# A change to a kernel

A Trainium2 kernel in raw Bass. Each change is traced through the code before it is run; then its result is given, and at the end why.

## The inputs

From the reference program:

~~~python
kernel_name = 'mk_adaln_ffn_d2_seqx_r4_91ae7b'
~~~

The reference program's inputs, by name, type and shape:

~~~text
x: float32 [32, 64, 1024]
cond_128: float32 [32, 128]
fside_S_0: float32 [64]
L0_cond_weight: float32 [64, 16, 9]
L0_cond_c_weight: float32 [64, 128]
L0_ffn_W: float32 [1024, 1024]
L0_ffn_b: float32 [1024]
L0_ffn_A: float32 [64, 1024]
L0_ffn_B: float32 [1024, 64]
L0_ffn_gate_w: float32 [4, 1024]
L0_ffn_gate_b: float32 [4]
L1_cond_W0: float32 [128, 128]
L1_cond_b0: float32 [128]
L1_cond_W1: float32 [128, 128]
L1_cond_b1: float32 [128]
L1_cond_W2: float32 [128, 8]
L1_cond_b2: float32 [8]
L1_cond_weight: float32 [8, 64, 64, 1]
L1_cond_bias_k: float32 [8, 64]
L1_ffn_W_base: float32 [1024, 1024]
L1_ffn_b_base: float32 [1024]
L1_ffn_W_router: float32 [8, 1024]
L1_ffn_b_router: float32 [8]
L1_ffn_lora_A: float32 [8, 1024, 16]
L1_ffn_lora_B: float32 [8, 16, 1024]
~~~

## The kernel

This version passes the check below. Parts that the changes do not touch are left out, as marked.

~~~python
from contextlib import ExitStack
import numpy as np
import concourse.bass as bass
from concourse import mybir
F32 = mybir.dt.float32
F32R = mybir.dt.float32r
ALU = mybir.AluOpType
ACT = mybir.ActivationFunctionType
AX_X = mybir.AxisListType.X
P = 128
NB, CH, D = 32, 64, 1024
TILES = NB * CH // P
PAIRS = TILES // 2
NCH = D // P
HK = NCH // 2
BANK = 512
GROUPS, TAPS, PAD = 4, 9, 4
GC = CH // GROUPS
POS = P // GC
QB = D // POS
QX = QB + 1
# ... lines 22 to 29 left out
W0COLS, W1COLS = D + HID0, D + HID1
FULL = 2
HALF = (432, 464)
PLAIN = (W0COLS - 2 * HALF[0], W1COLS - 2 * HALF[1])
REST = (D - 2 * HALF[0], D - 2 * HALF[1])
HMAX, PMAX = max(HALF), max(PLAIN)
A11, A12, A21, A22 = range(4)
S1, S2, S3, S4 = range(4)
B11, T3, B21, B22, T1, T2, T4 = range(7)
B12 = T3
SLOTS = 7
P1, P2, P3, P4, P5, P6, P7 = range(7)
SUMS_AT = (T1, T3, T4, T2)
T_AT = {i: SUMS_AT.index(i) for i in SUMS_AT}
KMIX = 8
# ... lines 45 to 51 stand in the diff
PK_B0 = PK_W2 + KMIX
PACK = PK_B0 + 2
RW_FS = 0
RW_GB = RW_FS + CH
RW_B2 = RW_GB + len(RANKS)
RW_RB = RW_B2 + KMIX
ROW = RW_RB + EXP
FR_C = ROW
FR_CW = FR_C + NB
FR_TAPS = FR_CW + CH
FRONT = FR_TAPS + GROUPS * 2 * P
AGG_PAIR, PREP_FIRST, PREP_LAST = 2, 3, 6
def layer(g):
    return g // PAIRS
def build(nc, x, xblk, front, wcat0, bcat0, bias0, wcat1, bcat1, b_base, pack, mixw, bias_k, out):
    x_t = x.rearrange("(t n) c h -> t (n c) h", n=2)
    out_t = out.rearrange("(t n) c h -> t (n c) h", n=2)
# ... lines 69 to 75 left out
    with ExitStack() as ctx:
# ... lines 77 to 80 left out
        def sem(name):
            return ctx.enter_context(nc.semaphore(name))
        with (nc.sbuf_tensor("wb_raw", [P, SLOTS, HK, HMAX], F32) as wb_raw,
              nc.sbuf_tensor("wp_raw", [P, NCH, PMAX], F32) as wp_raw,
              nc.sbuf_tensor("lb_raw", [P, D], F32) as lb_raw):
# ... lines 86 to 92 left out
        a_hi = sb("a_hi", [P, 4, HK, P], F32R)
        a_lo = sb("a_lo", [P, 4, HK, P], F32R)
        mixed = sb("mixed", [P, 4, HK, P])
        xs = [sb("xs0", [P, D]), sb("xs1", [P, D])]
        blk = [sb("blk0", [P, 2 * GROUPS * QX]), sb("blk1", [P, 2 * GROUPS * QX])]
        first_in = sb("first_in", [P, FRONT])
        rw = first_in[:, 0:ROW]
        filt = first_in[:, FR_TAPS:FRONT].rearrange("p (g c) -> p g c", g=GROUPS)
        ctx_row = sb("ctx_row", [P, 2, P])
        agg = sb("agg", [P, 2, P])
        u_sb = sb("u_sb", [P, 2, P])
# ... lines 104 to 112 left out
        ones = sb("ones", [P, P])
# ... lines 114 to 129 left out
        with nc.sbuf_tensor("w_raw", [P, NCH, W0COLS], F32) as w_raw:
# ... lines 131 to 133 left out
        with nc.sbuf_tensor("praw", [P, 4, HMAX], F32) as praw:
            pass
        prep_lo = sb("prep_lo", [P, 4, HMAX], F32R)
        with nc.sbuf_tensor("kernels_sb", [P, TILES * P], F32) as kernels_sb:
            pass
        prep_hi = sb("prep_hi", [P, 4, HMAX], F32R)
# ... lines 140 to 145 stand in the diff
        ctx_loaded, agg_loaded = sem("ctx_loaded"), sem("agg_loaded")
        blk_loaded = [sem("blk_loaded0"), sem("blk_loaded1")]
        x_loaded = [sem(f"x_loaded{q}") for q in range(4)]
        x_stored = [sem(f"x_stored{q}") for q in range(4)]
        slot_loaded = [sem(f"slot_loaded{i}") for i in range(SLOTS)]
        wp_loaded, lb_loaded = sem("wp_loaded"), sem("lb_loaded")
# ... lines 152 to 158 left out
        ahi_done = [sem(f"ahi_done{i}") for i in range(4)]
        alo_done = [sem(f"alo_done{i}") for i in range(4)]
# ... lines 161 to 169 left out
        mix_done, sum_done = sem("mix_done"), sem("sum_done")
# ... lines 171 to 173 left out
        c11_done, c12_done, c21_done, c22_done = sem("c11_done"), sem("c12_done"), sem("c21_done"), sem("c22_done")
        q_done = [sem("q0_done"), sem("q1_done")]
        took_p1, took_p5, took_u2, took_w = sem("took_p1"), sem("took_p5"), sem("took_u2"), sem("took_w")
        fin11, fin12, fin21, fin22 = sem("fin11"), sem("fin12"), sem("fin21"), sem("fin22")
        finq = [sem("finq0"), sem("finq1")]
        x_biased = [sem(f"x_biased{q}") for q in range(4)]
# ... lines 180 to 186 stand in the diff
        att_diag_done = sem("att_diag_done")
        agg_mm, agg_zero, agg_read = sem("agg_mm"), sem("agg_zero"), sem("agg_read")
        aggb_mm, aggb_copied = sem("aggb_mm"), sem("aggb_copied")
        block = ctx.enter_context(nc.Block())
        LAST = 2 * PAIRS - 1
        GATE0, GATE1 = 7, 6
        N_CONSTS = 9 + EXP
        CONVS = 2 * TILES
        def hi(part):
            return part.bitcast(F32)
        def region(q, l):
            return q // 2, *((0, HALF[l]) if q % 2 == 0 else (HALF[l], D))
        def slot_b(part, i, l):
            return part[:, i, :, 0:HALF[l]]
        def raw_block(kc, i):
            h = HALF[0]
# ... lines 203 to 227 left out
        def _(sp):
            def load_blocks(T):
                if T < TILES:
                    sp.dma_start(blk[T % 2][:, :], xblk[T]).then_inc(blk_loaded[T % 2], 16)
                elif T < 2 * TILES:
                    sp.dma_start(blk[T % 2][:, 0:D], x1_t[T - TILES]).then_inc(blk_loaded[T % 2], 16)
            def load_rows(g):
                if g <= LAST:
                    l = layer(g)
                    src = (ctx_d, aggb_d)[l].rearrange("(g n) c -> g (n c)", n=4)[g - PAIRS * l]
                    sp.dma_start(ctx_row[:, :, :].rearrange("p t c -> p (t c)"),
                                 src.partition_broadcast(P)).then_inc(ctx_loaded, 16)
            def load_agg(g):
                if PAIRS <= g <= LAST:
# ... lines 242 to 245 left out
            def load_x(q, g):
                l = layer(g)
                s, a, b = region(q, l)
                sp.dma_start(xs[s][:, a:b], (x_t, x1_t)[l][2 * (g - PAIRS * l) + s][:, a:b]).then_inc(x_loaded[q], 16)
            def store_x(q, g):
                l = layer(g)
                s, a, b = region(q, l)
                sp.dma_start((x1_t, out_t)[l][2 * (g - PAIRS * l) + s][:, a:b], xs[s][:, a:b]).then_inc(x_stored[q], 16)
# ... lines 254 to 259 stand in the diff
            for k in range(4, NCH):
                load_w(k)
            sp.dma_start(pk[:, :], pack).then_inc(s_mlp, 16)
            sp.dma_start(bias_raw[BIAS_HI:ROWS0, :], bias0).then_inc(s_bias0, 16)
            sp.dma_start(xs[1][:, :], bcat0).then_inc(s_lb, 16)
            load_x(0, 0)
# ... lines 266 to 272 stand in the diff
            load_rows(1)
            load_blocks(3)
            sp.wait_ge(bias_split, 1)
# ... lines 276 to 280 left out
            store_x(0, 0)
            sp.wait_ge(fin12, 1)
            sp.wait_ge(finq[0], 1)
            store_x(1, 0)
# ... lines 285 to 290 left out
            sp.wait_ge(mix_done, 6)
            load_blocks(4)
            sp.wait_ge(mix_done, 8)
# ... lines 294 to 306 left out
            for g in range(1, LAST + 1):
# ... lines 308 to 313 left out
                if g > 1:
# ... lines 315 to 317 left out
                    sp.wait_ge(fin12, g)
# ... lines 319 to 327 left out
                if g < LAST:
                    sp.wait_ge(mix_done, 2 * (2 * g + 2) + 2)
# ... lines 330 to 335 left out
                if g < LAST:
                    sp.wait_ge(mix_done, 2 * (2 * g + 3) + 2)
# ... lines 338 to 344 left out
                store_x(2, g)
                stored(2, g)
                if g < LAST and not turns:
                    load_x(2, g + 1)
            sp.wait_ge(fin22, LAST + 1)
            sp.wait_ge(finq[1], LAST + 1)
# ... lines 351 to 359 stand in the diff
            pool.memset(ident[:, :], 0.0).then_inc(consts, 1)
            pool.wait_ge(consts, 2)
            pool.affine_select(out=ident[:, :], in_=ident[:, :], compare_op=ALU.not_equal, fill=1.0, base=0,
                               pattern=[[-1, P]], channel_multiplier=1).then_inc(consts, 1)
            pool.affine_select(out=diag[:, :], in_=ones[:, 0:2 * OQ], compare_op=ALU.is_ge, fill=0.0, base=0,
# ... lines 365 to 372 left out
            pool.memset(hi(ut_lo[RANK:P, :, :]), 0.0).then_inc(consts, 1)
            pool.wait_ge(consts, N_CONSTS - 2)
            pool.memset(hi(ut_lo[BIAS_HI:BIAS_HI + 1, :, :]), 1.0).then_inc(consts, 1)
            pool.wait_ge(consts, N_CONSTS - 1)
            pool.memset(hi(ut_lo[BIAS_LO:BIAS_LO + 1, :, :]), 1.0).then_inc(consts, 1)
            pool.wait_ge(consts, N_CONSTS)
            def sums(g):
                n = 4 * (g - FULL)
                pool.wait_ge(alo_done[A21], g + 1)
                pool.wait_ge(alo_done[A22], g + 1)
                pool.tensor_tensor(mixed[:, A22, :, :], mixed[:, A21, :, :], mixed[:, A22, :, :], ALU.add).then_inc(s_sum, 1)
                pool.wait_ge(alo_done[A11], g + 1)
                pool.wait_ge(s_sum, n + 1)
                pool.tensor_tensor(mixed[:, A21, :, :], mixed[:, A11, :, :], mixed[:, A21, :, :], ALU.subtract).then_inc(s_sum, 1)
                pool.wait_ge(s_sum, n + 2)
                pool.tensor_tensor(mixed[:, A11, :, :], mixed[:, A22, :, :], mixed[:, A11, :, :], ALU.subtract).then_inc(s_sum, 1)
                pool.wait_ge(alo_done[A12], g + 1)
                pool.wait_ge(s_sum, n + 3)
                pool.tensor_tensor(mixed[:, A12, :, :], mixed[:, A12, :, :], mixed[:, A11, :, :], ALU.subtract).then_inc(s_sum, 1)
            def prep(g):
# ... lines 393 to 395 left out
                pool.tensor_tensor(prep_block(0), prep_block(1), prep_block(0), ALU.subtract).then_inc(prep_sum, 1)
                pool.tensor_tensor(prep_block(1), prep_block(3), prep_block(1), ALU.subtract).then_inc(prep_sum, 1)
                pool.wait_ge(prep_sum, n + 2)
                pool.tensor_tensor(prep_block(3), prep_block(3), prep_block(0), ALU.subtract).then_inc(prep_sum, 1)
                pool.wait_ge(prep_sum, n + 3)
                pool.tensor_tensor(prep_block(2), prep_block(2), prep_block(3), ALU.subtract).then_inc(prep_sum, 1)
            def add_base(q, g):
                if PAIRS <= g <= LAST:
                    s, a, b = region(q, 1)
                    pool.wait_ge(x_loaded[q], 16 * (g + 1))
                    pool.tensor_tensor(xs[s][:, a:b], xs[s][:, a:b], bbase[:, a:b], ALU.add).then_inc(x_biased[q], 1)
            pool.wait_ge(tlo_done[T2], HK)
# ... lines 408 to 425 left out
        def _(act):
            def split_w(k):
                i = (B11, B21)[k // HK]
                h = HALF[0]
                act.wait_ge(w_loaded[k], 16)
                act.copy(wb_hi[:, i:i + 2, k % HK, 0:h],
                         w_raw[:, k, 0:2 * h].rearrange("p (i c) -> p i c", i=2)).then_inc(whi_done, 1)
                act.copy(wp_hi[:, k, 0:PLAIN[0]], w_raw[:, k, 2 * h:]).then_inc(whi_done, 1)
            T_MADE = {T1: 1, T3: 2, T2: 3, T4: 4}
            def split_t(i, kc):
                act.wait_ge(t_sum, 4 * kc + T_MADE[i])
                act.copy(wb_hi[:, i, kc, 0:HALF[0]], raw_block(kc, T_AT[i])).then_inc(thi_done[i], 1)
# ... lines 438 to 441 left out
            def split_a(op, g):
                T = 2 * g + op // 2
                if layer(g) == 0:
                    act.wait_ge(sum_done, 2 * T + 2)
                else:
                    act.wait_ge(sum_done, 2 * T + 1 + op % 2)
                a_free(act, op, g)
                act.copy(a_hi[:, op, :, :], mixed[:, op, :, :]).then_inc(ahi_done[op], 1)
            S_AT = {S1: A22, S2: A11, S3: A21, S4: A12}
            S_USER = {S1: P5, S2: P6, S3: P7, S4: P3}
            def split_s(i, g):
# ... lines 453 to 458 left out
                act.copy(s_hi[:, i, :, :], mixed[:, S_AT[i], :, :]).then_inc(shi_done[i], 1)
            def split_ut(T):
                s, g = T % 2, T // 2
                act.wait_ge(ut_done, T + 1)
                if g > 0:
                    act.wait_ge((c12_done, c22_done)[s], g)
# ... lines 465 to 472 left out
            def prep_load(g):
                if g > PREP_FIRST:
                    act.wait_ge(prep_stored, 32 * (g - PREP_FIRST))
                kc = g - PREP_FIRST
                for n in range(2):
                    act.dma_start(praw[:, 2 * n:2 * n + 2, :].rearrange("p b c -> p (b c)"),
                                  wcat1[:, kc + HK * n, 0:2 * HMAX]).then_inc(prep_raw, 16)
# ... lines 480 to 488 left out
            def prep_store(g):
                kc = g - PREP_FIRST
                act.wait_ge(plo_done, 4 * (kc + 1))
                for dst, part in zip(ts_d, (prep_hi, prep_lo)):
                    act.dma_start(dst[:, :, kc, :].rearrange("s p c -> p s c"), hi(part[:, :, :])).then_inc(prep_stored, 16)
            def place_kernels(half):
# ... lines 495 to 497 left out
                dst = kernels_sb[:, :].rearrange("p (t n o) -> p t n o", t=TILES, n=2)
                for n in range(2):
                    rows_ = slice(CH * n, CH * n + CH)
                    act.copy(dst[rows_, :, n, CH // 2 * half:CH // 2 * (half + 1)], src[rows_]).then_inc(agg_read, 1)
            def load_slot(i, product):
                act.wait_ge(p_done[product], made(PAIRS - 1))
                if i in SUMS_AT:
                    act.wait_ge(prep_stored, 32 * (PREP_LAST - PREP_FIRST + 1))
                    for src, part in zip(ts_d, (wb_hi, wb_lo)):
                        act.dma_start(hi(slot_b(part, i, 1)), src[SUMS_AT.index(i)]).then_inc(slot_loaded[i], 16)
                else:
                    first = HK * (i in (B21, B22))
                    at = HALF[1] * (i == B22)
                    act.dma_start(slot_b(wb_raw, i, 1), wcat1[:, first:first + HK, at:at + HALF[1]]).then_inc(slot_loaded[i], 16)
# ... lines 512 to 516 left out
                act.wait_ge(wp_loaded, 16)
                for n in range(2):
                    act.copy(plain_part(wp_hi, n), plain_part(wp_raw, n)).then_inc(plain_hi, 1)
            def split_rank():
# ... lines 521 to 527 stand in the diff
            act.wait_ge(sum_done, 1)
# ... lines 529 to 536 stand in the diff
            act.wait_ge(s_lb, 16)
            act.copy(lb_hi[:, :], xs[1][:, :]).then_inc(lbhi_done, 1)
            act.wait_ge(s_bias0, 16)
# ... lines 540 to 549 left out
            split_a(A11, 1)
            split_a(A12, 1)
# ... lines 552 to 570 left out
            split_a(A22, 2)
            for i in S_ORDER:
                split_s(i, FULL)
            for g in range(FULL, LAST + 1):
                prepares = PREP_FIRST <= g <= PREP_LAST
                if g > FULL:
                    split_s(S2, g)
                    split_s(S4, g)
# ... lines 579 to 583 left out
                if g == PAIRS - 1:
                    act.wait_ge(pl_done, 2 * PAIRS)
                    act.dma_start(wp_raw[:, :, 0:PLAIN[1]], wcat1[:, :, 2 * HALF[1]:]).then_inc(wp_loaded, 16)
# ... lines 587 to 592 stand in the diff
                if prepares:
                    prep_split(0, g)
                    prep_split(1, g)
                if g == PAIRS - 1:
                    load_slot(B21, P2)
                if g < LAST:
                    split_a(A12, g + 1)
# ... lines 600 to 603 left out
                if g == PAIRS - 1:
                    split_plain()
                    load_slot(T4, P4)
                    split_slot(B11)
# ... lines 608 to 613 stand in the diff
                    prep_store(g)
                if g < LAST:
                    split_a(A21, g + 1)
                if g == AGG_PAIR:
# ... lines 618 to 634 stand in the diff
            def split_w_main(k):
                i = (B11, B21)[k // HK]
                h = HALF[0]
                dve.wait_ge(whi_done, 2 * k + 1)
                dve.tensor_tensor(wb_lo[:, i:i + 2, k % HK, 0:h], w_raw[:, k, 0:2 * h].rearrange("p (i c) -> p i c", i=2),
                                  hi(wb_hi[:, i:i + 2, k % HK, 0:h]), ALU.subtract).then_inc(wlo_done, 1)
            def split_w_plain(k):
                dve.wait_ge(whi_done, 2 * k + 2)
                dve.tensor_tensor(wp_lo[:, k, 0:PLAIN[0]], w_raw[:, k, 2 * HALF[0]:],
                                  hi(wp_hi[:, k, 0:PLAIN[0]]), ALU.subtract).then_inc(wlo_done, 1)
            def split_w(k):
                split_w_main(k)
                split_w_plain(k)
            def split_t(i, kc):
                dve.wait_ge(thi_done[i], kc + 1)
                dve.tensor_tensor(wb_lo[:, i, kc, 0:HALF[0]], raw_block(kc, T_AT[i]), hi(wb_hi[:, i, kc, 0:HALF[0]]),
                                  ALU.subtract).then_inc(tlo_done[i], 1)
            def t_sums(kc):
                dve.tensor_tensor(raw_block(kc, 0), raw_block(kc, 1), raw_block(kc, 0), ALU.subtract).then_inc(t_sum, 1)
                dve.tensor_tensor(raw_block(kc, 1), raw_block(kc, 3), raw_block(kc, 1), ALU.subtract).then_inc(t_sum, 1)
                dve.wait_ge(t_sum, 4 * kc + 1)
                dve.tensor_tensor(raw_block(kc, 3), raw_block(kc, 3), raw_block(kc, 0), ALU.subtract).then_inc(t_sum, 1)
                dve.wait_ge(t_sum, 4 * kc + 3)
                dve.tensor_tensor(raw_block(kc, 2), raw_block(kc, 2), raw_block(kc, 3), ALU.subtract).then_inc(t_sum, 1)
            def first_sums():
                dve.tensor_tensor(mixed[:, A22, :, :], mixed[:, A21, :, :], mixed[:, A22, :, :], ALU.add).then_inc(s_sum, 1)
                dve.tensor_tensor(mixed[:, A21, :, :], mixed[:, A11, :, :], mixed[:, A21, :, :], ALU.subtract).then_inc(s_sum, 1)
                dve.wait_ge(s_sum, 1)
                dve.tensor_tensor(mixed[:, A11, :, :], mixed[:, A22, :, :], mixed[:, A11, :, :], ALU.subtract).then_inc(s_sum, 1)
                dve.wait_ge(s_sum, 3)
                dve.tensor_tensor(mixed[:, A12, :, :], mixed[:, A12, :, :], mixed[:, A11, :, :], ALU.subtract).then_inc(s_sum, 1)
            def prep_split(b, g):
# ... lines 667 to 669 left out
                dve.tensor_tensor(prep_lo[:, b, :], prep_block(b), hi(prep_hi[:, b, :]), ALU.subtract).then_inc(plo_done, 1)
            def split_slot(i, n):
                dve.wait_ge(slot_hi[i], n + 1)
                dve.tensor_tensor(slot_part(wb_lo, i, n), slot_part(wb_raw, i, n), hi(slot_part(wb_hi, i, n)),
                                  ALU.subtract).then_inc(slot_lo[i], 1)
            def split_plain():
                for n in range(2):
                    dve.wait_ge(plain_hi, n + 1)
                    dve.tensor_tensor(plain_part(wp_lo, n), plain_part(wp_raw, n), hi(plain_part(wp_hi, n)),
                                      ALU.subtract).then_inc(plain_lo, 1)
            def split_rank():
                for n in range(2):
                    dve.wait_ge(rank_hi, n + 1)
                    dve.tensor_tensor(rank_part(lb_lo, n), rank_part(lb_raw, n), hi(rank_part(lb_hi, n)),
                                      ALU.subtract).then_inc(rank_lo, 1)
# ... lines 685 to 690 left out
            def sum_mix(T, n):
                s, g = T % 2, T // 2
                if 1 <= g <= FULL:
                    dve.wait_ge(alo_done[2 * s], g)
                    dve.wait_ge(alo_done[2 * s + 1], g)
                elif g > FULL:
                    for i in ((S2, S4), (S1, S3))[s]:
                        dve.wait_ge(slo_done[i], made(g - 1))
                if g > 0:
                    dve.wait_ge(ctx_loaded, 16 * g)
                dve.wait_ge(mix_done, 2 * T + n + 1)
                src = mix_bank(T, n)
                if T < TILES:
                    row = ctx_row[:, s:s + 1, CH * n:CH * n + CH].to_broadcast([P, POS, CH])
                    dst = mixed[:, 2 * s:2 * s + 2, :, CH * n:CH * n + CH].rearrange("p q a c -> p (q a) c")
                    dve.tensor_tensor(dst, src[:, :].rearrange("p (a c) -> p a c", c=CH), row, ALU.add).then_inc(sum_done, 1)
                else:
                    row = ctx_row[:, s:s + 1, :].to_broadcast([P, HK, P])
                    dve.tensor_tensor(mixed[:, 2 * s + n, :, :], src[:, :].rearrange("p (a c) -> p a c", c=P), row,
                                      ALU.add).then_inc(sum_done, 1)
            def split_a(op, g):
                dve.wait_ge(ahi_done[op], g + 1)
                dve.tensor_tensor(a_lo[:, op, :, :], mixed[:, op, :, :], hi(a_hi[:, op, :, :]),
                                  ALU.subtract).then_inc(alo_done[op], 1)
            S_AT = {S1: A22, S2: A11, S3: A21, S4: A12}
            def split_s(i, g):
                dve.wait_ge(shi_done[i], made(g))
                dve.tensor_tensor(s_lo[:, i, :, :], mixed[:, S_AT[i], :, :], hi(s_hi[:, i, :, :]),
                                  ALU.subtract).then_inc(slo_done[i], 1)
            def split_ut(T):
# ... lines 721 to 723 left out
                if T < TILES:
                    dve.tensor_tensor(ut_hi[RANK:P, s, :], src[RANK:P, :], hi(ut_hi[RANK:P, s, :]),
                                      ALU.subtract).then_inc(utlo_done, 1)
                else:
                    dve.tensor_tensor(ut_lo[:, s, :], src, hi(ut_hi[:, s, :]), ALU.subtract).then_inc(utlo_done, 1)
            def gate0(T):
# ... lines 730 to 741 left out
                dve.tensor_scalar(st[:, 0:1], pm[:, 3:4], -1.0, None, ALU.mult).then_inc(gate_max, 1)
# ... lines 743 to 749 left out
                for j, r in enumerate(RANKS):
                    dve.tensor_scalar(u_sb[:, s, :].rearrange("p (d r) -> p d r", d=2)[:, :, r0:r],
                                      hid[:, r0:r].unsqueeze(1).to_broadcast([P, 2, r - r0]),
                                      kw[:, j:j + 1], None, ALU.mult).then_inc(gated, 1)
                    r0 = r
            def gate1(T):
# ... lines 756 to 772 left out
                dve.tensor_tensor(u_sb[:, s, :].rearrange("p (e r) -> p e r", r=ER),
                                  hid[:, 0:P].rearrange("p (e r) -> p e r", r=ER),
                                  sc[:, :].unsqueeze(2).to_broadcast([P, EXP, ER]), ALU.mult).then_inc(gated, 4)
# ... lines 776 to 780 left out
            def take(src, q, g, done):
                l = layer(g)
                s, a, _ = region(q, l)
                b = a + HALF[l]
                if l == 0:
                    dve.wait_ge(x_loaded[q], 16 * (g + 1))
                else:
                    dve.wait_ge(x_biased[q], g - PAIRS + 1)
                dve.tensor_tensor(xs[s][:, a:b], src[:, 0:HALF[l]], xs[s][:, a:b], ALU.add).then_inc(done, 1)
            def take_plain(s, g):
# ... lines 791 to 794 left out
                else:
                    dve.wait_ge(x_biased[q], g - PAIRS + 1)
                dve.wait_ge(q_done[s], g + 1)
# ... lines 798 to 830 stand in the diff
            split_a(A21, 0)
            split_a(A22, 0)
            dve.wait_ge(consts, N_CONSTS)
            gate0(0)
            dve.wait_ge(lbhi_done, 1)
            dve.tensor_tensor(lb_lo[0:RANK, :], xs[1][0:RANK, :], hi(lb_hi[0:RANK, :]), ALU.subtract).then_inc(lblo_done, 1)
            dve.wait_ge(lbhi_done, 2)
            dve.tensor_tensor(lb_lo[BIAS_LO:ROWS0, :], bias_raw[BIAS_LO:ROWS0, :], hi(lb_lo[BIAS_LO:ROWS0, :]),
                              ALU.subtract).then_inc(bias_split, 1)
            dve.wait_ge(mlp_mm, 3)
            dve.tensor_tensor(att[:, 0, :], b_m[0:NB, 2 * NB:2 * NB + KMIX], rw[0:NB, RW_B2:RW_B2 + KMIX],
                              ALU.add).then_inc(att_op, 1)
# ... lines 843 to 845 left out
            dve.tensor_scalar(stat[:, 1:2], stat[:, 0:1], -1.0, None, ALU.mult).then_inc(att_op, 1)
# ... lines 847 to 849 left out
            dve.tensor_scalar(att_rep[:, :, :], att[:, 1, :].unsqueeze(1).to_broadcast([NB, 2 * OQ, KMIX]),
                              stat[:, 3:4], None, ALU.mult).then_inc(att_op, 1)
# ... lines 852 to 855 left out
            for n in range(2):
                rows_ = slice(CH * n, CH * n + CH)
                dve.tensor_tensor(att_diag[rows_, :, :],
                                  diag[rows_, OQ * n:OQ * n + OQ].unsqueeze(2).to_broadcast([CH, OQ, TILES]),
                                  att_all[rows_, :].rearrange("p (t n) -> p n t", n=2)[:, n:n + 1, :].to_broadcast([CH, OQ, TILES]),
                                  ALU.mult).then_inc(att_diag_done, 1)
# ... lines 862 to 864 left out
            def finish_second(s, g):
                dve.wait_ge((c12_done, c22_done)[s], g + 1)
# ... lines 867 to 873 left out
            dve.tensor_copy(aggb_sb[:, :], b_m[0:NB, 2 * P:2 * P + CH]).then_inc(aggb_copied, 1)
# ... lines 875 to 918 left out
            for g in range(FULL, LAST + 1):
# ... lines 920 to 960 left out
                dve.wait_ge(p_done[P6], made(g))
# ... lines 962 to 966 left out
                if g < LAST:
                    sum_mix(2 * g + 3, 1)
                dve.wait_ge(c21_done, g + 1)
                take(b_w, 2, g, took_w)
                take_plain(1, g)
                if g < LAST:
                    split_a(A21, g + 1)
                    split_a(A22, g + 1)
                dve.wait_ge(p_done[P7], made(g))
                dve.wait_ge(took_w, made(g))
                take(b_x, 2, g, fin21)
                if g == PAIRS - 1:
                    split_slot(B21, 1)
                if g < LAST:
                    split_s(S1, g + 1)
# ... lines 982 to 997 stand in the diff
                    for side in range(2):
                        taps = filt[:, g, (1 - side) * P:(2 - side) * P].rearrange("p (a c) -> p a c", c=GC)
                        ins = pe.matmul(dst, blk[s][:, at + side:at + side + QB], taps,
                                        start=(side == 0), stop=(side == 1))
                ins.then_inc(mix_done, 1)
            def mix_half(T, b, dst_bank):
                s = T % 2
                pe.wait_ge(blk_loaded[s], 16 * (T // 2) + 16)
                pe.wait_ge(agg_loaded, 16 * (T // 2 - PAIRS) + 16)
                for c in range(HK):
                    k = HK * b + c
                    ins = pe.matmul(dst_bank[:, c * P:(c + 1) * P], blk[s][:, k * P:(k + 1) * P], agg[:, s, :],
                                    start=True, stop=True)
                ins.then_inc(mix_done, 1)
            def mixture(T, n, dst_bank):
                if T < TILES:
# ... lines 1014 to 1016 left out
            def plain(T):
# ... lines 1018 to 1022 left out
                dst = b_p[s][:, 0:PLAIN[l]]
                for k in range(NCH):
                    op = 2 * s + k // HK
                    if k % HK == 0:
                        pe.wait_ge(alo_done[op], g + 1)
# ... lines 1028 to 1032 left out
            def product(g, n, dst_bank, x_hi, x_lo, i, first=True, between=None):
# ... lines 1034 to 1039 left out
                dst = dst_bank[:, 0:HALF[l]]
                w_hi, w_lo = slot_b(wb_hi, i, l), slot_b(wb_lo, i, l)
                for k in range(HK):
                    if k == HK - 1 and between is not None:
                        between()
                    pe.matmul(dst, x_hi[:, k, :], w_hi[:, k, :], start=(first and k == 0), stop=False,
                              skip_group_check=not first)
                    pe.matmul(dst, x_hi[:, k, :], w_lo[:, k, :], start=False, stop=False, skip_group_check=not first)
                    ins = pe.matmul(dst, x_lo[:, k, :], w_hi[:, k, :], start=False, stop=(k == HK - 1),
                                    skip_group_check=not first)
                ins.then_inc(p_done[n], 1)
            def product_a(g, n, dst_bank, op, i, first=True):
                product(g, n, dst_bank, a_hi[:, op, :, :], a_lo[:, op, :, :], i, first)
            def product_s(g, n, dst_bank, op, i, first=True, between=None):
                pe.wait_ge(slo_done[op], made(g))
                product(g, n, dst_bank, s_hi[:, op, :, :], s_lo[:, op, :, :], i, first, between)
            def turn_u(T):
                s = T % 2
                pe.wait_ge(gated, 4 * T + 4)
                if T > 0:
# ... lines 1060 to 1068 stand in the diff
                    pe.wait_ge(uthi_second, T + 1)
                    ins = pe.matmul(dst, ut_lo[0:ROWS0, s, :], lb_lo[0:ROWS0, a:b], start=False, stop=True,
                                    skip_group_check=True)
                else:
                    pe.matmul(dst, ut_hi[:, s, :], lb_hi[:, a:b], start=False, stop=False, skip_group_check=True)
                    pe.matmul(dst, ut_hi[:, s, :], lb_lo[:, a:b], start=False, stop=False, skip_group_check=True)
                    ins = pe.matmul(dst, ut_lo[:, s, :], lb_hi[:, a:b], start=False, stop=True, skip_group_check=True)
                ins.then_inc(done, 1)
# ... lines 1077 to 1079 left out
            def keep_warm(count):
                for _ in range(count):
                    pe.matmul(b_y[:, 0:P], ones[:, :], ones[:, :], start=True, stop=True)
            first = (b_p[0], b_x, b_y)
            second = (b_p[1], b_z, b_w)
            def dense0(T, k):
                s, g = T % 2, T // 2
                op, kc, h = 2 * s + k // HK, k % HK, HALF[0]
# ... lines 1088 to 1090 left out
                parts = ((banks[0][:, 0:PLAIN[0]], wp_hi[:, k, 0:PLAIN[0]], wp_lo[:, k, 0:PLAIN[0]]),
                         (banks[1][:, 0:h], wb_hi[:, i, kc, 0:h], wb_lo[:, i, kc, 0:h]),
                         (banks[2][:, 0:h], wb_hi[:, i + 1, kc, 0:h], wb_lo[:, i + 1, kc, 0:h]))
                last = k == NCH - 1
                if T == 0 and k == 0:
                    pe.wait_ge(first_hi, 1)
                elif kc == 0:
                    pe.wait_ge(ahi_done[op], g + 1)
                if T == 0 and k == 1:
                    pe.wait_ge(ahi_done[op], g + 1)
                if T == 0:
                    pe.wait_ge(whi_done, 2 * k + 2)
                for dst, w_hi, _ in parts:
                    pe.matmul(dst, x_hi, w_hi, start=(k == 0), stop=False)
                if T == 0:
# ... lines 1106 to 1112 stand in the diff
                    if last and n == 0:
                        ins.then_inc(pl_done, 1)
                if T == 2 * FULL - 1 and k == HK - 1:
# ... lines 1116 to 1118 left out
            def rank0(T):
                h, s = HALF[0], T % 2
                banks = (first, second)[s]
                lora(T, banks[1], 0, h, (c11_done, c21_done)[s])
                lora(T, banks[2], h, 2 * h, (c12_done, c22_done)[s])
                lora(T, banks[0], 2 * h, D, q_done[s])
# ... lines 1125 to 1140 left out
            def second_tile(g):
                t1, t2 = 2 * g, 2 * g + 1
# ... lines 1143 to 1156 left out
                for k in range(6, NCH):
                    dense0(t2, k)
                    if g == 0 and k == 6:
                        pe.wait_ge(s_bk, 16)
                        pe.wait_ge(att_copied, 1)
                        pe.matmul(b_m[0:NB, 2 * P:2 * P + CH], att_all[0:KMIX, :], bk[:, :], start=True,
# ... lines 1163 to 1165 left out
                conv_half(t1 + 2, 0, b_m)
                pe.wait_ge(fin11, g + 1)
                conv_half(t1 + 2, 1, b_x)
                pe.wait_ge(fin12, g + 1)
                conv_half(t2 + 2, 0, b_y)
                turn_u(t2)
                pe.wait_ge(sum_done, 2 * (t1 + 2) + 1)
                conv_half(t2 + 2, 1, b_m)
# ... lines 1174 to 1186 stand in the diff
            for k in range(2):
                dense0(0, k)
            pe.wait_ge(sum_done, 1)
            conv_half(1, 0, b_m)
            for k in range(2, 4):
                dense0(0, k)
            pe.wait_ge(sum_done, 2)
            conv_half(1, 1, b_w)
# ... lines 1195 to 1201 stand in the diff
            for k in range(NCH):
                dense0(2, k)
            pe.wait_ge(sum_done, 8)
# ... lines 1205 to 1212 left out
            for g in range(FULL, LAST + 1):
                l = layer(g)
                h = HALF[l]
                t1, t2 = 2 * g, 2 * g + 1
# ... lines 1217 to 1238 left out
                pe.wait_ge(fin12, g)
# ... lines 1240 to 1252 left out
                if g < LAST:
                    pe.wait_ge(sum_done, 2 * (t1 + 2) + 2)
# ... lines 1255 to 1261 left out
                if g == FULL:
                    pe.wait_ge(tlo_done[T2], HK)
                pe.wait_ge(took_p1, made(g))
                product_s(g, P6, b_x, S2, T2, first=False)
                if g < LAST:
                    pe.wait_ge(fin11, g + 1)
                    mixture(t2 + 2, 1, b_z)
                lora(t2, b_w, 0, h, c21_done)
                lora(t2, b_p[1], 2 * h, D, q_done[1])
# ... lines 1271 to 1273 left out
                if g == FULL:
                    pe.wait_ge(tlo_done[T3], HK)
                pe.wait_ge(took_u2, made(g))
                product_s(g, P7, b_x, S3, T3, first=False)
                pe.wait_ge(took_p5, made(g))
                def rank22():
# ... lines 1280 to 1286 stand in the diff
    x = a["x"]
    xp = np.pad(x, ((0, 0), (0, 0), (PAD, PAD))).reshape(TILES, 2, GROUPS, GC, QX, POS)[..., ::-1]
    xblk = xp.transpose(0, 3, 5, 1, 2, 4).reshape(TILES, P, 2 * GROUPS * QX)
    toep = np.zeros((GROUPS, GC, TOEP, GC), np.float32)
    w = a["L0_cond_weight"].reshape(GROUPS, GC, GC, TAPS)[..., ::-1]
    toep[:, :, POS - 1:POS - 1 + TAPS, :] = w.transpose(0, 2, 3, 1)
    taps = np.stack([toep[:, :, p:p + 2 * P // GC, :] for p in range(POS)], axis=2)
    taps = taps.reshape(GROUPS, P, 2 * P).transpose(1, 0, 2)
    wcat0 = np.concatenate([a["L0_ffn_W"], a["L0_ffn_A"], a["L0_ffn_gate_w"]]).T.reshape(P, NCH, W0COLS)
    lora_a = a["L1_ffn_lora_A"].transpose(0, 2, 1).reshape(EXP * ER, D)
    wcat1 = np.concatenate([a["L1_ffn_W_base"], lora_a, a["L1_ffn_W_router"]]).T
    wcat1 = wcat1.reshape(NCH, P, W1COLS).transpose(1, 0, 2)
    bcat0 = np.concatenate([a["L0_ffn_B"].T, a["L0_ffn_B"].T])
    bias0 = np.zeros((ROWS0 - BIAS_HI, D), np.float32)
# ... lines 1301 to 1325 left out
~~~

## The check

Each version is built for the chip and then run in the instruction-level simulator with its race detector on. The run must end, and the outputs must be finite and agree with the reference within bounds. A version can fail by a data race, a semaphore race, a deadlock, NaN or inf, wrong values, a read of memory that it has not written, or a refusal by the build. The simulator fills memory that was never written with NaN and refuses most reads of bytes that still belong to an earlier tile.

## Change 1, to the kernel above

~~~diff
--- before.py
+++ after.py
@@ -45,7 +45,7 @@
 OQ = P // (2 * KMIX)
 MIXES = CH // OQ
 EMB = 128
-WARM, WARM_WEIGHTS = 11, 2
+WARM, WARM_WEIGHTS = 10, 1
 PK_W0 = 0
 PK_W1 = PK_W0 + EMB
 PK_W2 = PK_W1 + EMB
@@ -140,6 +140,7 @@
         b_x, b_y, b_z, b_w = bank("b_x"), bank("b_y"), bank("b_z"), bank("b_w")
         b_p = [bank("b_p0"), bank("b_p1")]
         b_m, b_u = bank("b_m"), bank("b_u")
+        s_sample = sem("s_sample")
         s_front, s_mlp, s_bk, s_mixw = sem("s_front"), sem("s_mlp"), sem("s_bk"), sem("s_mixw")
         s_lb, s_bias0, s_bbase = sem("s_lb"), sem("s_bias0"), sem("s_bbase")
         w_loaded = [sem(f"w_loaded{k}") for k in range(NCH)]
@@ -180,7 +181,7 @@
         gate_op, gate_max, exp_done = sem("gate_op"), sem("gate_max"), sem("exp_done")
         gated, ut_done = sem("gated"), sem("ut_done")
         consts = sem("consts")
-        first_sum, first_hi = sem("first_sum"), sem("first_hi")
+        first_sum, first_hi, first_lo = sem("first_sum"), sem("first_hi"), sem("first_lo")
         ctx_terms, ctx_mm, ctx_sum = sem("ctx_terms"), sem("ctx_mm"), sem("ctx_sum")
         mlp_mm, mlp_h = sem("mlp_mm"), sem("mlp_h")
         att_op, att_exp, att_t, att_copied = sem("att_op"), sem("att_exp"), sem("att_t"), sem("att_copied")
@@ -254,6 +255,7 @@
             def stored(q, g):
                 sp.wait_ge(x_stored[q], 16 * (g + 1))
             sp.dma_start(first_in[:, :], front).then_inc(s_front, 16)
+            sp.dma_start(blk[0][:, GROUPS * QX:], xblk[0][:, GROUPS * QX:]).then_inc(blk_loaded[0], 16)
             for k in range(4):
                 load_w(k)
             load_blocks(1)
@@ -266,7 +268,7 @@
             load_x(1, 0)
             sp.wait_ge(mix_done, 2)
             load_blocks(2)
-            sp.wait_ge(ctx_sum, 2)
+            sp.wait_ge(ctx_sum, 3)
             sp.dma_start(ctx_d, ctx_sb[:, :]).then_inc(ctx_stored, 16)
             sp.wait_ge(ctx_stored, 16)
             sp.wait_ge(sum_done, 4)
@@ -351,9 +353,14 @@
             store_x(3, LAST)
             sp.wait_ge(fin12, LAST + 1)
             sp.wait_ge(finq[0], LAST + 1)
-            store_x(1, LAST)
-            for q in range(4):
+            h = HALF[1]
+            last_rows = out_t[TILES - 2]
+            sp.dma_start(last_rows[:, h + h // 2:D], xs[0][:, h + h // 2:D]).then_inc(x_stored[1], 16)
+            sp.wait_ge(fin12, LAST + 2)
+            sp.dma_start(last_rows[:, h:h + h // 2], xs[0][:, h:h + h // 2]).then_inc(x_stored[1], 16)
+            for q in (0, 2, 3):
                 stored(q, LAST)
+            sp.wait_ge(x_stored[1], 16 * (LAST + 2))
         @block.gpsimd
         def _(pool):
             pool.memset(ones[:, :], 1.0).then_inc(consts, 1)
@@ -521,7 +528,7 @@
                 act.wait_ge(lb_loaded, 16)
                 for n in range(2):
                     act.copy(rank_part(lb_hi, n), rank_part(lb_raw, n)).then_inc(rank_hi, 1)
-            act.dma_start(blk[0][:, :], xblk[0]).then_inc(blk_loaded[0], 16)
+            act.dma_start(blk[0][:, 0:GROUPS * QX], xblk[0][:, 0:GROUPS * QX]).then_inc(s_sample, 16)
             act.dma_start(bk[:, :], bias_k).then_inc(s_bk, 16)
             split_w(0)
             split_w(1)
@@ -529,8 +536,9 @@
             act.wait_ge(first_sum, 1)
             act.copy(a_hi[:, A11, 0, :], mixed[:, A11, 0, :]).then_inc(first_hi, 1)
             act.copy(a_hi[:, A11, 1:, :], mixed[:, A11, 1:, :]).then_inc(ahi_done[A11], 1)
+            split_w(2)
             split_a(A12, 0)
-            for k in range(2, NCH):
+            for k in range(3, NCH):
                 split_w(k)
             split_a(A21, 0)
             split_a(A22, 0)
@@ -587,6 +595,12 @@
                 gate_exp(2 * g + 1)
                 if g == PAIRS - 1:
                     load_slot(B11, P1)
+                if g == PAIRS:
+                    load_slot(B22, P3)
+                    act.wait_ge(c12_done, PAIRS)
+                    act.wait_ge(c22_done, PAIRS)
+                    act.dma_start(lb_raw[:, :], bcat1).then_inc(lb_loaded, 16)
+                    load_slot(T2, P6)
                 split_ut(2 * g)
                 if g < LAST:
                     split_a(A11, g + 1)
@@ -608,6 +622,7 @@
                     load_slot(T1, P5)
                     split_slot(B21)
                 if g == PAIRS:
+                    load_slot(T3, P7)
                     split_rank()
                     split_slot(B22)
                 if prepares:
@@ -618,17 +633,8 @@
                     place_kernels(1)
                 if g < LAST:
                     split_a(A22, g + 1)
-                if g == PAIRS - 1:
-                    load_slot(T2, P6)
                 if g < LAST:
                     split_s(S1, g + 1)
-                if g == PAIRS - 1:
-                    load_slot(T3, P7)
-                    act.wait_ge(c12_done, PAIRS)
-                    act.wait_ge(c22_done, PAIRS)
-                    act.dma_start(lb_raw[:, :], bcat1).then_inc(lb_loaded, 16)
-                    load_slot(B22, P3)
-                if g < LAST:
                     split_s(S3, g + 1)
         @block.vector
         def _(dve):
@@ -798,33 +804,46 @@
                 dve.tensor_tensor(xs[s][:, 2 * HALF[l]:D], b_p[s][:, 0:REST[l]], xs[s][:, 2 * HALF[l]:D],
                                   ALU.add).then_inc(finq[s], 1)
             dve.wait_ge(s_front, 16)
-            dve.tensor_tensor(u_sb[:, :, :].rearrange("p t (n c) -> p (t n) c", c=CH),
-                              first_in[:, FR_CW:FR_CW + CH].unsqueeze(1).to_broadcast([P, 4, CH]),
-                              first_in[:, FR_C:FR_C + 4].unsqueeze(2).to_broadcast([P, 4, CH]), ALU.mult).then_inc(ctx_terms, 1)
-            dve.wait_ge(ctx_mm, 1)
-            dve.tensor_tensor(ctx_row[:, :, :].rearrange("p t (n c) -> p (t n) c", c=CH),
-                              b_z[:, CH:5 * CH].rearrange("p (n c) -> p n c", n=4),
-                              rw[:, RW_FS:RW_FS + CH].unsqueeze(1).to_broadcast([P, 4, CH]), ALU.add).then_inc(ctx_sum, 1)
-            dve.wait_ge(ctx_sum, 1)
-            split_w_main(0)
-            sum_mix(0, 0)
-            split_w_plain(0)
-            dve.wait_ge(mix_done, 2)
-            for q in (A11, A12):
+            for t in range(2):
+                dve.tensor_tensor(u_sb[:, t, :].rearrange("p (n c) -> p n c", c=CH),
+                                  first_in[:, FR_CW:FR_CW + CH].unsqueeze(1).to_broadcast([P, 2, CH]),
+                                  first_in[:, FR_C + 2 * t:FR_C + 2 * t + 2].unsqueeze(2).to_broadcast([P, 2, CH]),
+                                  ALU.mult).then_inc(ctx_terms, 1)
+            def first_rows(t):
+                dve.wait_ge(ctx_mm, 2 * t + 1)
+                dve.tensor_tensor(ctx_row[:, t, :].rearrange("p (n c) -> p n c", c=CH),
+                                  b_z[:, P * (t + 1):P * (t + 2)].rearrange("p (n c) -> p n c", c=CH),
+                                  rw[:, RW_FS:RW_FS + CH].unsqueeze(1).to_broadcast([P, 2, CH]), ALU.add).then_inc(ctx_sum, 1)
+            def first_half(q):
+                dve.wait_ge(mix_done, 2)
                 dve.tensor_tensor(mixed[:, q, :, CH:P],
                                   mix_bank(0, 1)[:, 4 * CH * q:4 * CH * (q + 1)].rearrange("p (a c) -> p a c", c=CH),
                                   ctx_row[:, 0:1, CH:P].to_broadcast([P, HK, CH]),
                                   ALU.add).then_inc((first_sum, sum_done)[q], 1)
-            split_a(A11, 0)
-            split_w(1)
+            first_rows(0)
+            dve.wait_ge(ctx_sum, 1)
+            sum_mix(0, 0)
+            split_w_main(0)
+            first_half(A11)
+            split_w_plain(0)
+            dve.wait_ge(first_hi, 1)
+            dve.tensor_tensor(a_lo[:, A11, 0, :], mixed[:, A11, 0, :], hi(a_hi[:, A11, 0, :]), ALU.subtract).then_inc(first_lo, 1)
+            split_w_main(1)
+            dve.wait_ge(ahi_done[A11], 1)
+            dve.tensor_tensor(a_lo[:, A11, 1:, :], mixed[:, A11, 1:, :], hi(a_hi[:, A11, 1:, :]),
+                              ALU.subtract).then_inc(alo_done[A11], 1)
+            split_w_plain(1)
+            first_half(A12)
+            first_rows(1)
+            split_w(2)
             split_a(A12, 0)
-            split_w(2)
             split_w(3)
+            dve.wait_ge(ctx_sum, 2)
             sum_mix(1, 0)
             split_w(4)
             split_w(5)
             sum_mix(1, 1)
-            dve.wait_ge(ctx_mm, 2)
+            dve.wait_ge(ctx_mm, 3)
             dve.tensor_tensor(ctx_sb[:, :], b_z[0:NB, 0:CH], rw[0:NB, RW_FS:RW_FS + CH], ALU.add).then_inc(ctx_sum, 1)
             split_w(6)
             split_w(7)
@@ -982,16 +1001,24 @@
                 dve.wait_ge(c22_done, g + 1)
                 dve.wait_ge(took_p5, made(g))
                 take(b_x, 3, g, fin22)
-                dve.wait_ge(c12_done, g + 1)
                 dve.wait_ge(took_u2, made(g))
-                take(b_y, 1, g, fin12)
-                if g < LAST:
+                if g < LAST:
+                    dve.wait_ge(c12_done, g + 1)
+                    take(b_y, 1, g, fin12)
                     split_s(S3, g + 1)
+                else:
+                    h = HALF[1]
+                    for n, (a, b) in enumerate(((h // 2, h), (0, h // 2))):
+                        dve.wait_ge(c12_done, LAST + 1 + n)
+                        dve.tensor_tensor(xs[0][:, h + a:h + b], b_y[:, a:b], xs[0][:, h + a:h + b], ALU.add).then_inc(fin12, 1)
         @block.tensor
         def _(pe):
             def conv_half(T, n, dst_bank):
                 s = T % 2
-                pe.wait_ge(blk_loaded[s], 16 * (T // 2) + 16)
+                if T == 0 and n == 0:
+                    pe.wait_ge(s_sample, 16)
+                else:
+                    pe.wait_ge(blk_loaded[s], 16 * (T // 2) + 16)
                 for g in range(GROUPS):
                     at = (n * GROUPS + g) * QX
                     dst = dst_bank[:, :].rearrange("p (a c) -> p a c", c=CH)[:, :, g * GC:(g + 1) * GC]
@@ -1060,9 +1087,9 @@
                     pe.wait_ge(utlo_done, T)
                     pe.wait_ge(uthi_second, min(T, TILES))
                 pe.transpose(b_u[:, P * s:P * s + P], u_sb[:, s, :], ident[:, :]).then_inc(ut_done, 1)
-            def lora(T, dst_bank, a, b, done):
+            def lora(T, dst_bank, a, b, done, at=0):
                 s = T % 2
-                dst = dst_bank[:, 0:b - a]
+                dst = dst_bank[:, at:at + b - a]
                 pe.wait_ge(utlo_done, T + 1)
                 if T < TILES:
                     pe.matmul(dst, ut_hi[:, s, :], lb_hi[:, a:b], start=False, stop=False, skip_group_check=True)
@@ -1106,7 +1133,11 @@
                     pe.wait_ge(wlo_done, 2 * k + 2)
                 for dst, _, w_lo in parts:
                     pe.matmul(dst, x_hi, w_lo, start=False, stop=False)
-                if kc == 0:
+                if T == 0 and k == 0:
+                    pe.wait_ge(first_lo, 1)
+                elif kc == 0:
+                    pe.wait_ge(alo_done[op], g + 1)
+                if T == 0 and k == 1:
                     pe.wait_ge(alo_done[op], g + 1)
                 for n, (dst, w_hi, _) in enumerate(parts):
                     ins = pe.matmul(dst, x_lo, w_hi, start=False, stop=last)
@@ -1174,13 +1205,16 @@
                 rank0(t2)
             pe.wait_ge(consts, 1)
             keep_warm(WARM)
-            pe.wait_ge(ctx_terms, 1)
-            pe.matmul(b_z[:, CH:5 * CH], ones[:, :], u_sb[:, :, :].rearrange("p t c -> p (t c)"),
-                      start=True, stop=True).then_inc(ctx_mm, 1)
+            def first_rows(t):
+                pe.wait_ge(ctx_terms, t + 1)
+                pe.matmul(b_z[:, P * (t + 1):P * (t + 2)], ones[:, :], u_sb[:, t, :], start=True,
+                          stop=True).then_inc(ctx_mm, 1)
             pe.wait_ge(s_front, 16)
             conv_half(0, 0, b_m)
+            first_rows(0)
             conv_half(0, 1, b_w)
             pe.wait_ge(ctx_sum, 1)
+            first_rows(1)
             pe.matmul(b_z[0:NB, 0:CH], first_in[:, FR_C:FR_C + NB], first_in[:, FR_CW:FR_CW + CH],
                       start=True, stop=True).then_inc(ctx_mm, 1)
             keep_warm(WARM_WEIGHTS)
@@ -1195,7 +1229,7 @@
             for k in range(4, NCH):
                 dense0(0, k)
             pe.wait_ge(sum_done, 4)
-            pe.wait_ge(ctx_sum, 2)
+            pe.wait_ge(ctx_sum, 3)
             second_tile(0)
             pe.wait_ge(sum_done, 7)
             pe.wait_ge(finq[0], 1)
@@ -1280,7 +1314,11 @@
                     pe.wait_ge(fin21, g + 1)
                     lora(t2, b_x, h, 2 * h, c22_done)
                 product_s(g, P3, b_y, S4, B22, first=False, between=rank22)
-                lora(t1, b_y, h, 2 * h, c12_done)
+                if g < LAST:
+                    lora(t1, b_y, h, 2 * h, c12_done)
+                else:
+                    lora(t1, b_y, h + h // 2, 2 * h, c12_done, h // 2)
+                    lora(t1, b_y, h, h + h // 2, c12_done)
 _OUT = (NB, CH, D)
 def _layout(inp):
     a = {k: np.asarray(v) for k, v in inp.items()}
~~~

### Trace

1. Hunks in order.
- `WARM, WARM_WEIGHTS = 10, 1`: fewer filler matmuls into `b_y`.
- New semaphores `s_sample`, `first_lo`.
- SP loads the upper half of `blk[0]` on `blk_loaded[0]`; its `ctx_sum` wait goes from 2 to 3.
- SP tail: `store_x(1, LAST)` becomes two DMAs on `x_stored[1]`, with a wait `fin12 >= LAST + 2` between them.
- ACT loads the lower half of `blk[0]` on `s_sample`; `split_w(2)` moves ahead of `split_a(A12, 0)`.
- ACT: loads of B22, T2, T3 and `lb_raw` move from the end of trip 7 into trip 8; `split_s(S1)` and `split_s(S3)` merge.
- DVE prologue: `u_sb` and `ctx_row` in two halves, `first_half`, `a_lo[A11]` in two parts; `ctx_terms`, `ctx_mm`, `ctx_sum`, banks `b_z`, `b_w`.
- DVE tail: the last take from `b_y` in two halves on `c12_done`, `fin12`.
- PE: `conv_half` waits `s_sample`; `lora` gains `at`; `dense0` waits `first_lo`; `first_rows(t)`; last `lora` into `b_y` in two.

2. Constants: TILES = 16, PAIRS = 8, LAST = 15, HALF[1] = 464, h//2 = 232, QX = 129, GROUPS*QX = 516.

3. `blk[0]` halves. `conv_half(0, 0)` reads `at = g*129`, up to column 387+1+128 = 516, which is ACT's half, and waits `s_sample >= 16`. `conv_half(0, 1)` reads 516..1032 and waits `blk_loaded[0] >= 16`, SP's half. Could `load_blocks(2)` help fill that 16? It is issued behind `sp.wait_ge(mix_done, 2)`, which needs `conv_half(0, 1)` finished. For T = 2 the wait is 32, two full DMAs. The counts are as before.

4. Context counts. `ctx_terms`: 1 for t = 0, 2 for t = 1; PE waits `t + 1`. `ctx_mm`: 1 from `first_rows(0)`, 2 from `first_rows(1)`, 3 from the `b_z[0:NB, 0:CH]` matmul. `ctx_sum`: 1 and 2 from DVE `first_rows`, 3 from `ctx_sb`. SP's store of `ctx_sb` and PE's wait ahead of `second_tile(0)` both moved to 3, matching.

5. Bank `b_z` in the prologue. PE writes columns 128:256 (`ctx_mm` 1). DVE `first_rows(0)` waits `2*0+1 = 1` and reads them. Does PE write the bank during that read? Its next two `b_z` matmuls stand behind `pe.wait_ge(ctx_sum, 1)`. DVE `first_rows(1)` waits `2*1+1 = 3`, so both are complete before it reads 256:384. The next PE use of `b_z`, through `second`, follows `ctx_sum >= 3`. The `start=True` on the third matmul clears bits only, so columns 256:384 keep their data. No overlap here.

6. Prologue order for cycles. DVE `first_rows(0)` needs only PE's `first_rows(0)`, which needs `ctx_terms` 1, issued first on DVE. `sum_mix(0, 0)` gives `sum_done` 1 and needs `mix_done` 1. `first_half(A11)` needs `mix_done` 2 and gives `first_sum`; ACT then gives `first_hi` and `ahi_done[A11]`; DVE gives `first_lo` and `alo_done[A11]`. PE `dense0(0, 0)` needs `wlo_done >= 2`: DVE order is main(0), plain(0), main(1), plain(1), so 2k+2 still marks k complete. `ctx_mm` 3 arrives before `dense0`, so DVE `first_rows(1)` does not wait on anything downstream. ACT `split_a(A12, 0)` needs `sum_done >= 2` from `first_half(A12)`, which needs nothing from ACT past `split_w(1)`. The chain is acyclic on the printed lines.

7. Data for the new reads. `a_lo[:, A11, 0, :]` reads `mixed[:, A11, 0, :]`, written by `sum_mix(0, 0)` and `first_half(A11)`; `first_hi` comes after ACT's waits on `sum_done` 1 and `first_sum` 1. `dense0(0, 0)` reads chunk 0 behind `first_lo`, and k = 1 waits `alo_done[A11] >= 1`. `sum_mix(1, 0)` reads `ctx_row[:, 1]` behind the new `dve.wait_ge(ctx_sum, 2)`. `gate0(0)` rewrites `u_sb` later on DVE, after the wait `ctx_mm >= 3`. All operands are fp32 with one PSUM input at most.

8. Moved slot loads. Each `load_slot` keeps `p_done[product] >= made(7)`, and `lb_raw` keeps its `c12_done`, `c22_done >= 8` waits. All these come from PE trip 7, which needs from ACT only work issued by the end of ACT trip 7 (`split_s(S1, 8)`, `split_s(S3, 8)` feed trip 8). `load_slot(T3, P7)` precedes `split_rank()` in trip 8; PE uses T3 at P7. The waits of `product` on `slot_loaded` and `slot_lo` (lines 1034 to 1039) are left out and are not judged.

9. Tail counts. `c12_done` is 15 after trip 14. In trip 15 the first `lora` (a = 696, b = 928, at = 232) makes 16 and the second (a = 464, b = 696, at = 0) makes 17. DVE waits 16 then 17. `fin12` becomes 16 then 17; SP waits 16, stores columns 696:1024, waits 17, stores 464:696. `x_stored[1]` ends at 16*17 = 272 = `16 * (LAST + 2)`, the full total of all its DMAs. The values agree, and the columns line up: `b_y[:, 232:464]` goes with `xs[0][:, 696:928]`.

10. Bank `b_y` in trip 15. PE issues six matmuls in a row: three into `b_y[:, 232:464]`, the last incrementing `c12_done` to 16, then three into `b_y[:, 0:232]`. The only wait in the second `lora` is `pe.wait_ge(utlo_done, T + 1)` with T = 30, already met by the first call. DVE n = 0 waits `took_u2` and `c12_done >= 16`, then reads `b_y[:, 232:464]` on all 128 partitions. Is that read ordered against the second `lora`? It does not wait for 17, and PE does not wait for `fin12 >= 16` before writing. So a PE write and a DVE read on the same bank and quadrants have no semaphore between them.

11. Do disjoint columns save it? The Trainium skill, "PSUM — Partial Sum Buffer", states that two engines on one bank and quadrant collide even at disjoint columns, that an error is raised and reads can return wrong data, and that guarding must go by bank and quadrant, not by address. `bank("b_y")` is one bank: 464 fp32 columns are 1856 bytes of its 2048. DVE might by timing arrive late, behind `take(b_x, 3, g, fin22)`, but `c22_done` is incremented before P3's last chunk and gives no order against the later `lora`. The pair is unordered on every schedule.

12. Accumulation in that bank: both calls use `start=False` onto columns P3 and earlier products wrote, so the sums are intact. `keep_warm` counts change no data that is read.

13. Weighing. The prologue counts, the `blk[0]` split and the tail semaphore totals close. The moved loads rest partly on unprinted waits but show no cycle. The one fault shown by printed lines is in trip 15: DVE's read of `b_y[:, 232:464]` against PE's matmuls into `b_y[:, 0:232]`, same bank, no ordering. The forecast is a PSUM bank conflict reported as a data race at the end of the run.

Verdict before the run: it fails with a data race (chance of passing: 14 in 100).

### Result

The version failed with a data race.

~~~text
PsumBankConflict: PSUM bank conflict (core 0): DVE READ(b_y) and the earlier PE WRITE(b_y) both use PSUM bank 1, partitions 0-31, and nothing orders them: the earlier instruction is PE instruction #2822 and engine DVE is only synchronized with PE instructions through #2819.
Prior Instruction I-6901 :  PE Matmult out=[dt.float32@b_y_set:[[512, 128], [1, 232]]] in=[dt.float32r@lb_hi_set+464:[[1024, 128], [1, 232]], dt.float32r@ut_lo_set:[[256, 128], [1, 128]]] start_tensor_calc=False stop_tensor_calc=True tile_size=(128, 128) tile_position=(0, 0)  update:S[c12_done]++1
Current Instruction I-3361 : DVE TensorTensor wait:S[c12_done]>=16 out=[dt.float32@xs0_set+696:[[1024, 128], [1, 232]]] in=[dt.float32@b_y_set+232:[[512, 128], [1, 232]], dt.float32@xs0_set+696:[[1024, 128], [1, 232]]] op=AluOpType.add  update:S[fin12]++1
~~~

## Trying a fix

Step 10 found this fault. PE #2822 is the closing matmul of the second `lora`, into `b_y[:, 0:232]`; #2819 closes the first, which `c12_done>=16` covers. The DVE read at `b_y_set+232` must finish before #2820, so PE has to wait for its `fin12` increment.

~~~diff
--- before.py
+++ after.py
@@ -1319,4 +1319,5 @@
                 else:
                     lora(t1, b_y, h + h // 2, 2 * h, c12_done, h // 2)
+                    pe.wait_ge(fin12, LAST + 1)
                     lora(t1, b_y, h, h + h // 2, c12_done)
 _OUT = (NB, CH, D)
~~~

`fin12` stands at 15 after trip 14, and the first half take makes it 16, so PE starts its second `lora` only after that read. DVE needs only `c12_done` 16 and earlier PE work to get there, so no cycle appears. The second take still waits for 17. The remaining risk is a fault that this report hid, perhaps in the moved slot loads; the one added wait weighs little. Chance of passing: 90 in 100.

The patched version passed the check.

The run confirms that ordering the first take before the second `lora` closes the conflict in the simulator; the patched version was not run on a chip. The patch cures the fault, giving up the overlap of that read with the second `lora` but keeping both half stores. "PE has to wait" is false: the first take could wait for `c12_done` 17. "needs only" also is: `take(b_x, 3, g, fin22)` waits for Pool's `x_biased[3]`.

## Why change 1 failed

The deciding rule comes from the Trainium skill, "PSUM — Partial Sum Buffer": two engines on one bank and quadrant collide even at disjoint columns. Before the change one `lora` was the trip's last write to the bank, and one take waited for its count. By that page a chip would be harmed where the accesses overlap in time: a collision error and possibly wrong reads (not run).

The trace in hindsight. Steps 10 and 11 decided it, and both hold.

Step 6 is false in "needs nothing from ACT past `split_w(1)`". DVE first waits `first_hi` and `ahi_done[A11]`, which ACT increments after `split_w(1)`. Both precede `split_a(A12, 0)`, so no cycle arises.

Step 7's "All operands are fp32" is false: the output `a_lo` is `F32R`.

Steps 8 and 12 rested on left-out lines. The patched version keeps the moved loads, the prologue and the split `lora`, and it passed. That supports both steps for the simulator, the sums of the two calls included, though no run tested those hunks alone. Step 11 took `bank` as one bank without its definition; the message names bank 1. The trace named no second fault, and the passing run showed none.

To carry over. When a final matmul group is split into column halves so that evacuation starts early, check whether both halves lie in one PSUM bank and quadrant. If they do, either the first reader's wait count must also cover PE's writes of the second half, or PE must wait for the first half's read before it writes the second.
